# A change to a kernel

A Trainium2 kernel in raw Bass. Each change is traced through the code before it is run; then its result is given, and at the end why.

## The inputs

From the reference program:

~~~python
kernel_name = 'mk_flamingo_gated_d1_seqx_r4_c88f54'
~~~

The reference program's inputs, by name, type and shape:

~~~text
x: float32 [32, 112, 256]
ctx_1024: float32 [32, 375, 256]
g_xattn: float32 [1]
g_ffn: float32 [1]
L0_xattn_Wq: float32 [256, 256]
L0_xattn_bq: float32 [256]
L0_xattn_Wk: float32 [256, 256]
L0_xattn_bk: float32 [256]
L0_xattn_Wv: float32 [256, 256]
L0_xattn_bv: float32 [256]
L0_xattn_Wo: float32 [256, 256]
L0_xattn_bo: float32 [256]
L0_xattn_w1: float32 [64, 3]
L0_xattn_b1: float32 [64]
L0_xattn_w2: float32 [64, 64]
L0_xattn_b2: float32 [64]
L0_xattn_w3: float32 [1, 64]
L0_xattn_b3: float32 [1]
L0_ffn_w_gate: float32 [1024, 256]
L0_ffn_w_up: float32 [1024, 256]
L0_ffn_w_down: float32 [256, 1024]
~~~

## The kernel

This version passes the check below. Parts that the changes do not touch are left out, as marked.

~~~python
import math
from contextlib import ExitStack
import concourse.bass as bass
from concourse import mybir
F32 = mybir.dt.float32
BF16 = mybir.dt.bfloat16
ALU = mybir.AluOpType
ACT = mybir.ActivationFunctionType
AX = mybir.AxisListType
B, SQ, SK, D = 32, 112, 375, 256
H, DK = 16, 16
P = 128
C = D // P
HG = P // DK
KC = 3
KR = SK // KC
VW = 32
F = 1024
FC = F // P
DH = 64
LOG_T_MIN, LOG_T_MAX = math.log(0.1), math.log(10.0)
EPS = 1e-5
ROUND = 1.5 * 2.0 ** 23
FLT_MAX = 3.4028234663852886e38
PARTS = 3
K_STACK = [0, 1, 2, 0, 1, 0]
STACK = len(K_STACK) * DK
MROW = STACK
SLOTS = 8
RING = 4
BACK = 20
LOOP_FROM = 6
TURNS = (B - 2 - LOOP_FROM) // RING
def attention(nc, cst, x_d, ctx_d, qbounce, res, st2):
    es = ExitStack()
    with es:
        def sb(name, shape, dt=F32):
            return es.enter_context(nc.sbuf_tensor(name, shape, dt))
        def ps(name, shape, dt=F32):
            return es.enter_context(nc.psum_tensor(name, shape, dt))
        def sem(name):
            return es.enter_context(nc.semaphore(name))
# ... lines 43 to 49 left out
        ident, identb = sb("ident_sb", [P, P]), sb("identb_sb", [P, P], BF16)
        hmask = sb("hmask_sb", [P, HG])
        tgbo = sb("tgbo", [P, D])
        st1, mv = sb("st1", [SQ, B, 6]), sb("mv", [SQ, B, 2])
        rstd, vpe, sdev = sb("rstd", [SQ, B]), sb("vpe", [SQ, B]), sb("sdev", [SQ, B])
        ctxt = sb("ctxt", [P, RING, C, SK])
        xn, xnt = sb("xn", [SQ, D]), sb("xnt", [P, C, SQ])
# ... lines 57 to 63 left out
        nmp, nmr, nmt = sb("nmp", [SQ, PARTS, H], BF16), sb("nmr", [SQ, H]), sb("nmt", [PARTS * H, SQ], BF16)
# ... lines 65 to 73 left out
        rl, on, onn, ong = sb("rl", [SQ, H]), sb("on", [SQ, D]), sb("onn", [SQ, D]), sb("ong", [SQ, D])
# ... lines 75 to 77 left out
        RIDE, RIDE_M = KC * SQ, (KC + 1) * SQ
        p_o = ps("p_o", [P, H // 4, SQ])
        p_m = ps("p_m", [P, 512])
        s_gate = sem("s_gate")
        s_w, s_x, s_k = sem("s_weights"), sem("s_x_loaded"), sem("s_consts")
        s_ctx = [sem(f"s_ctx{i}") for i in range(RING)]
        s_pre = sem("s_setup_dve")
        s_prp, s_pra = sem("s_setup_pool"), sem("s_setup_act")
        s_xn, s_xt, s_xtc = sem("s_xn"), sem("s_xt"), sem("s_xt_copied")
# ... lines 87 to 95 left out
        s_h1, s_g1, s_h2, s_g2, s_h3, s_lt, s_ltx, s_c = (sem(f"s_mlp_{i}") for i in ("h1", "g1", "h2", "g2", "h3", "logt", "clip", "c"))
# ... lines 97 to 99 left out
        WEIGHTS = 15
        TGBO = 3
        def count(per_batch, n_s, j, extra=0):
            return per_batch * n_s + extra + (RING * per_batch) * j
        def ring_count(per_use, n_s, j, ring=RING):
            return per_use * (n_s // ring + 1) + (RING // ring * per_use) * j
        def pair_count(n_s, j):
            return n_s // 2 + 2 * j
        def held(engine, value):
            return value if isinstance(value, int) else engine.snap(value)
        ORDER = [(0, "K0"), (1, "K1"), (2, "OP"), (3, "H2"), (3, "Q"), (4, "V0"), (5, "V1"), (6, "OB")]
        RIDERS = {0: ["OT"], 1: ["XT", "MT"], 2: ["H1"], 3: ["H3"]}
        def active(piece, n):
            if piece in ("V0", "V1"):
                return 0 <= n < B
            if piece in ("XT", "K0", "K1", "Q"):
                return 0 <= n + 1 < B
            if piece == "MT":
                return 0 <= n - 1 < B
            if piece in ("H1", "H2", "H3"):
                return n % 2 == 0 and 2 <= n <= B
            if piece in ("OT", "OP"):
                return 0 <= n - 4 < B
            return 0 <= n - 3 < B
# ... lines 124 to 135 left out
        def before(piece, n, j):
            names = [q for _, q in ORDER]
            at = names.index(piece)
            while n >= -1:
                at -= 1
                if at < 0:
                    n, at = n - 1, len(names) - 1
                if n >= -1 and active(names[at], n):
                    return emptied(names[at], n, j)
            return None
        def timeline(engine, slot):
            for t in range(-SLOTS, SLOTS * LOOP_FROM):
                slot(t, 0)
            with engine.Fori(0, TURNS) as j:
                for u in range(SLOTS * RING):
                    slot(SLOTS * LOOP_FROM + u, j)
            for t in range(SLOTS * (LOOP_FROM + RING * TURNS), SLOTS * (B + 4)):
                slot(t, 0)
        block = es.enter_context(nc.Block())
        @block.sync
        def _(sp):
            sp.dma_start(res[:, :, :], x_d.rearrange("b s d -> s b d")).then_inc(s_x, 16)
            for i in range(2):
                sp.dma_start(ctxt[:, i], ctx_d[i].rearrange("(c p) k -> p c k", p=P)).then_inc(s_ctx[i], 16)
            for dst, name in ((wq, "wqt"), (wk, "wkt"), (wv, "wvt"), (wo, "wot")):
                sp.dma_start(dst[:, :, :], cst[name].rearrange("(c p) o -> p c o", p=P)).then_inc(s_w, 16)
            for dst, name in ((bq, "bq"), (bk, "bk"), (bv, "bv"), (bo, "bo"), (w2t, "w2t"), (w3b, "w3b"),
                              (b1, "b1"), (b2, "b2"), (b3, "b3"), (gx, "gx")):
                sp.dma_start(dst[:, :], cst[name]).then_inc(s_w, 16)
            sp.dma_start(w1b[:, :, :], cst["w1b"]).then_inc(s_w, 16)
            sp.dma_start(ident[:, :], cst["ident"]).then_inc(s_k, 16)
            sp.dma_start(hmask[:, :], cst["hmask"]).then_inc(s_k, 16)
            def slot(t, j):
                n, p = divmod(t, SLOTS)
                f = n + 1
                if p == 0 and n >= 0 and n + 2 < B:
                    src = ctx_d[held(sp, n + 2 + RING * j)]
                    if n >= 2:
                        sp.wait_ge(s_vmm, count(2, n - 2, j, 2))
                    sp.dma_start(ctxt[:, (n + 2) % RING], src.rearrange("(c p) k -> p c k", p=P)).then_inc(s_ctx[(n + 2) % RING], 16)
                if p == 1 and 0 <= n - 1 < B:
                    b = n - 1
                    sp.wait_ge(s_mtc, count(1, b, j, 1))
                    sp.dma_start(qst[b % RING][MROW:MROW + PARTS], nmt[:, :]).then_inc(s_mrow, 16)
                if p == 4 and f < B:
                    if f >= RING:
                        sp.wait_ge(s_st, count(2 * SLOTS, f - RING, j, 2 * SLOTS))
                        sp.sem_inc(s_gate, 1)
                    sp.wait_ge(s_kp2, count(2, f, j, 2))
                    for i, part in enumerate(K_STACK):
                        for c in range(C):
                            dst = kst[f % RING][i * DK:(i + 1) * DK].rearrange("d (h c) k -> d h c k", c=C)[:, :, c, :]
                            sp.dma_start(dst, kp[:, f % 2, c, part, :]).then_inc(s_kst[f % RING], 16)
                    sp.wait_ge(s_qp2, count(1, f, j, 1))
                    sp.dma_start(qbounce[f % RING].rearrange("r (p c) q -> p r (c q)", c=C),
                                 qp[:, f % 2].rearrange("p r c q -> p r (c q)")).then_inc(s_qd, 16)
                    sp.wait_ge(s_qd, count(16, f, j, 16))
                    for row, first in ((0, 0), (3, 1), (5, 2)):
                        src = qbounce[f % RING][first:PARTS].rearrange("r (d h) q -> (r d) (h q)", d=DK)
                        dst = qst[f % RING][row * DK:(row + PARTS - first) * DK].rearrange("p h q -> p (h q)")
                        sp.dma_start(dst, src).then_inc(s_qst[f % RING], 16)
            timeline(sp, slot)
        @block.gpsimd
        def _(pool):
            for i in range(RING):
                nc.gpsimd.memset(va[i][:, :, :, DK:VW], 1.0).then_inc(s_prp, 1)
                pool.wait_ge(s_prp, 2 * i + 1)
                nc.gpsimd.memset(kst[i][MROW:MROW + PARTS, :, :], 1.0).then_inc(s_prp, 1)
                pool.wait_ge(s_prp, 2 * i + 2)
            def slot(t, j):
                n, p = divmod(t, SLOTS)
                f, m = n + 1, n - 3
                if p == 0 and 0 <= n - 1 < B:
                    b = n - 1
                    src = nm[:, b % RING, :]
                    pool.wait_ge(s_max, count(SLOTS, b, j, SLOTS))
                    if b > 0:
                        pool.wait_ge(s_mt, count(1, b, j))
                    pool.sem_inc(s_gate, 1)
                    nc.gpsimd.tensor_scalar(nmp[:, 0], src, 1.0, 0.0, ALU.mult, ALU.add).then_inc(s_mpx, 1)
                    pool.wait_ge(s_mpx, count(3, b, j, 1))
                    nc.gpsimd.tensor_tensor(nmr[:, :], src, nmp[:, 0], ALU.subtract).then_inc(s_mpx, 1)
                    pool.wait_ge(s_mpx, count(3, b, j, 2))
                    pool.sem_inc(s_gate, 1)
                    nc.gpsimd.tensor_scalar(nmp[:, 1], nmr[:, :], 1.0, 0.0, ALU.mult, ALU.add).then_inc(s_mpx, 1)
                    pool.wait_ge(s_mpx, count(3, b, j, 3))
                    nc.gpsimd.tensor_tensor(nmp[:, 2], nmr[:, :], nmp[:, 1], ALU.subtract).then_inc(s_mp, 1)
                if p in (0, 1) and f < B:
                    c = p
                    pool.wait_ge(s_kr1, count(2, f, j, c + 1))
                    pool.sem_inc(s_gate, 1)
                    nc.gpsimd.tensor_scalar(kp[:, f % 2, c, 1], r1k[:, c], 1.0, 0.0, ALU.mult, ALU.add).then_inc(s_kp1, 1)
                    pool.wait_ge(s_kp1, count(2, f, j, c + 1))
                    nc.gpsimd.tensor_tensor(kp[:, f % 2, c, 2], r1k[:, c], kp[:, f % 2, c, 1], ALU.subtract).then_inc(s_kp2, 1)
                if p == 3 and f < B:
                    pool.wait_ge(s_qr1, count(2, f, j, 2))
                    pool.sem_inc(s_gate, 1)
                    nc.gpsimd.tensor_scalar(qp[:, f % 2, 1], r1q[:, :, :], 1.0, 0.0, ALU.mult, ALU.add).then_inc(s_qp1, 1)
                    pool.wait_ge(s_qp1, count(1, f, j, 1))
                    nc.gpsimd.tensor_tensor(qp[:, f % 2, 0], r1q[:, :, :], qp[:, f % 2, 1], ALU.subtract).then_inc(s_qp2, 1)
                if p == 6 and 0 <= m < B:
                    if m == 0:
                        pool.wait_ge(s_x, 16)
                        pool.wait_ge(s_pre, TGBO)
                    if m > 0:
                        pool.wait_ge(s_x2, count(1, m, j))
                    nc.gpsimd.tensor_tensor(xb[:, :], res[:, m + RING * j, :], tgbo[0:SQ, :], ALU.add).then_inc(s_xb, 1)
                    pool.wait_ge(s_on, count(1, m, j, 1))
                    pool.sem_inc(s_gate, 1)
                    nc.gpsimd.tensor_scalar(onn[:, :], on[:, :], 0.0, -FLT_MAX, ALU.min, ALU.max).then_inc(s_onx, 1)
                    nc.gpsimd.tensor_scalar(on[:, :], on[:, :], FLT_MAX, 0.0, ALU.min, ALU.max).then_inc(s_onx, 1)
                    if m > 0:
                        pool.wait_ge(s_ott, count(1, m, j))
                    pool.wait_ge(s_onx, count(2, m, j, 2))
                    nc.gpsimd.tensor_tensor(ong[:, :], onn[:, :], on[:, :], ALU.add).then_inc(s_ong, 1)
            timeline(pool, slot)
# ... lines 252 to 254 left out
            def chain(ins):
                steps[0] += 1
                ins.then_inc(s_pre, 1)
                dve.wait_ge(s_pre, steps[0])
# ... lines 259 to 315 left out
                    def upto(i):
                        dve.wait_ge(s_fx, 7 * (n // 2 - 1) + i + (7 * 2) * j)
# ... lines 318 to 375 left out
        def _(act):
# ... lines 377 to 380 left out
            def slot(t, j):
# ... lines 382 to 397 left out
                if p == 2 and f < B:
# ... lines 399 to 401 left out
                    for c in range(C):
                        last = nc.scalar.copy(xnt[:, c, :], p_t[c][:, RIDE:RIDE + SQ])
                    last.then_inc(s_xtc, 1)
                if p == 3 and pair:
                    act.wait_ge(s_h2, pair_count(n, j))
                    if n > 2:
                        act.wait_ge(s_h3, pair_count(n, j) - 1)
                    nc.scalar.activation(hid2[:, :], p_m[0:DH, 0:2 * H], ACT.Gelu, bias=b2[:, 0:1]).then_inc(s_g2, 1)
                if 0 <= t - 1 < SLOTS * B:
                    ne, pe_ = divmod(t - 1, SLOTS)
# ... lines 412 to 420 left out
                if 0 <= r < SLOTS * B:
# ... lines 422 to 424 left out
                    for i in range(2):
                        h = 2 * pr + i
                        act.wait_ge(s_st, count(2 * SLOTS, nr, j, h + 1))
                        if h == 0 and nr % 2 == 0:
                            act.wait_ge(s_c, nr // 2 + 1 + 2 * j)
                        nc.scalar.activation(pt[:, (2 * r + i) % 8], p_t[i][0:KR, 0:RIDE].rearrange("k (c q) -> k c q", c=KC), ACT.Exp,
                                             scale=ct[0:KR, nr % RING, h:h + 1]).then_inc(s_e2, 1)
                if p == 2 and pair:
                    act.wait_ge(s_h1, pair_count(n, j))
                    if n > 2:
                        act.wait_ge(s_h2, pair_count(n, j) - 1)
                    nc.scalar.activation(hid1[:, :], p_t[0][0:DH, RIDE:RIDE + 2 * H], ACT.Gelu, bias=b1[:, 0:1]).then_inc(s_g1, 1)
                if p == 3 and pair:
                    act.wait_ge(s_h3, pair_count(n, j))
                    nc.scalar.activation(lt[:, :], p_t[0][:, RIDE:RIDE + 2 * H], ACT.Identity, bias=b3[:, 0:1]).then_inc(s_lt, 1)
                if p == 4 and pair:
                    act.wait_ge(s_ltx, 3 * (n // 2) + 6 * j)
                    r0 = (n - 2) % RING
                    nc.scalar.activation(ct[:, r0:r0 + 2].rearrange("p b h -> p (b h)"), lt2[:, :], ACT.Exp, scale=-1.0).then_inc(s_c, 1)
                if p in (0, 1) and f < B:
                    c = p
# ... lines 446 to 457 left out
                if p == 5 and 0 <= m < B:
                    act.wait_ge(s_pv, count(4, m, j, 4))
                    if m > 0:
                        act.wait_ge(s_ob, count(1, m, j))
                    nc.scalar.copy(oa[:, :, :], p_o[:, :, :]).then_inc(s_oc, 1)
            timeline(act, slot)
        @block.tensor
        def _(pe):
            pe.wait_ge(s_pre, 11)
            def take(piece, n, j):
                free = before(piece, n, j)
                if free is not None:
                    pe.wait_ge(*free)
            def slot(t, j):
                n, p = divmod(t, SLOTS)
                f, m, m4 = n + 1, n - 3, n - 4
                mm = nc.tensor.matmul
                if p == 3 and active("H2", n):
                    take("H2", n, j)
                    pe.wait_ge(s_g1, pair_count(n, j))
                    pe.sem_inc(s_gate, 1)
                    mm(p_m[0:DH, 0:2 * H], w2t[:, :], hid1[:, :], start=True, stop=True).then_inc(s_h2, 1)
                if 0 <= t < SLOTS * B:
                    if p == 0:
# ... lines 482 to 503 left out
                if p == 3 and f < B:
                    take("Q", n, j)
                    pe.wait_ge(s_xtc, count(1, f, j, 1))
                    for c in range(C):
                        for k in range(C):
# ... lines 509 to 527 left out
                if 0 <= r < SLOTS * B:
                    nr, pr = divmod(r, SLOTS)
                    if pr == 0:
                        pe.wait_ge(s_mrow, count(16, nr, j, 16))
                        if nr == 0:
                            pe.wait_ge(s_prp, 2 * RING)
                    for i in range(2):
                        h = 2 * pr + i
# ... lines 536 to 547 left out
                if p == 1 and active("XT", n):
                    pe.wait_ge(s_xn, count(1, f, j, 1))
                    for c in range(C):
                        last = nc.tensor.transpose(p_t[c][:, RIDE:RIDE + SQ], xn[:, c * P:(c + 1) * P], ident[0:SQ, 0:SQ])
                    last.then_inc(s_xt, 1)
                if p == 1 and active("MT", n):
                    pe.wait_ge(s_mp, count(1, n - 1, j, 1))
                    pe.sem_inc(s_gate, 1)
                    nc.tensor.transpose(p_t[0].ap().bitcast(BF16)[0:PARTS * H, 2 * RIDE_M:2 * RIDE_M + SQ], nmp[:, :, :].rearrange("q r h -> q (r h)"),
                                        identb[0:SQ, 0:SQ]).then_inc(s_mt, 1)
                if p == 2 and active("H1", n):
                    pe.wait_ge(s_feat, pair_count(n, j))
# ... lines 560 to 562 left out
                    mm(hp, w1b[0:SQ, 1], nm[:, r0:r0 + 2].rearrange("q b h -> q (b h)"), start=False, stop=False)
                    mm(hp, w1b[0:SQ, 2], fd[:, :], start=False, stop=True).then_inc(s_h1, 1)
                if p == 3 and active("H3", n):
                    pe.wait_ge(s_g2, pair_count(n, j))
                    mm(p_t[0][:, RIDE:RIDE + 2 * H], w3b[:, :], hid2[:, :], start=True, stop=True).then_inc(s_h3, 1)
                g = r - 2
                if 0 <= g < SLOTS * B and g % 2 == 1:
# ... lines 570 to 582 left out
def ffn(nc, cst, res, st2, out_d):
    es = ExitStack()
    with es:
        def sb(name, shape, dt=F32):
            return es.enter_context(nc.sbuf_tensor(name, shape, dt))
        def ps(name, shape, dt=F32):
            return es.enter_context(nc.psum_tensor(name, shape, dt))
        def sem(name):
            return es.enter_context(nc.semaphore(name))
        WC = D * F // P
        wraw = [sb(f"wraw{i}", [P, WC]) for i in range(3)]
        wq8 = [sb(f"wq8_{i}", [P, WC], BF16) for i in range(3)]
        wsum, wtot = sb("wsum", [P, 3]), sb("wtot", [P, 3])
        wscale = sb("wscale", [P, 3])
        ones, identb, ident = sb("ones", [P, P]), sb("identb2", [P, P], BF16), sb("ident2", [P, P])
        gf, tgf, tgd = sb("gf_sb", [P, 1]), sb("tgf", [P, 1]), sb("tgd", [P, 1])
        mv, rstd, vpe, sdev = sb("mv2", [SQ, B, 2]), sb("rstd2", [SQ, B]), sb("vpe2", [SQ, B]), sb("sdev2", [SQ, B])
        xn = [sb(f"fxn{i}", [SQ, D]) for i in range(2)]
        xr = [sb(f"fxr{i}", [SQ, D]) for i in range(2)]
        xq = [sb(f"fxq{i}", [SQ, D], BF16) for i in range(2)]
        xqt = [sb(f"fxqt{i}", [P, C, SQ], BF16) for i in range(2)]
        sc = [sb(f"fsc{i}", [SQ, 12]) for i in range(2)]
        sg = [sb(f"fsg{i}", [SQ, F]) for i in range(2)]
        hh = [sb(f"fh{i}", [SQ, F]) for i in range(2)]
        hr = [sb(f"fhr{i}", [SQ, F]) for i in range(2)]
        hq = [sb(f"fhq{i}", [SQ, F], BF16) for i in range(2)]
        hqt = [sb(f"fhqt{i}", [P, FC, SQ], BF16) for i in range(2)]
        yo = [sb(f"fyo{i}", [SQ, D]) for i in range(2)]
        p_g, p_u = ps("p_g", [P, F]), ps("p_u", [P, F])
        p_xt = ps("p_xt", [P, C, SQ], BF16)
        p_ht = ps("p_ht", [P, FC, SQ], BF16)
        p_y = [ps(f"p_y{i}", [P, 512]) for i in range(2)]
        s_w, s_pre, s_pra, s_prp, s_tot = (sem(f"s_f_{i}") for i in ("weights", "setup_dve", "setup_act", "setup_pool", "wtotals"))
        s_xn, s_sx, s_xr, s_xc, s_xq, s_xt, s_xtc = (sem(f"s_f_{i}") for i in ("xn", "xscale", "xround", "xclip", "xquant", "xt", "xt_copied"))
        s_gu, s_sg, s_h, s_sh, s_hr, s_hc, s_hq = (sem(f"s_f_{i}") for i in ("gateup", "silu", "h", "hscale", "hround", "hclip", "hquant"))
        s_ht, s_htc, s_y, s_yo = (sem(f"s_f_{i}") for i in ("ht", "ht_copied", "down", "y"))
        s_out = [sem("s_f_out0"), sem("s_f_out1")]
        s_gate = sem("s_f_gate")
        block = es.enter_context(nc.Block())
        @block.sync
        def _(sp):
            sp.dma_start(wraw[0][:, :], cst["wgt"].rearrange("(c p) o -> p c o", p=P)).then_inc(s_w, 16)
            sp.dma_start(wraw[1][:, :], cst["wut"].rearrange("(c p) o -> p c o", p=P)).then_inc(s_w, 16)
            sp.dma_start(wraw[2][:, :], cst["wdt"].rearrange("(c p) o -> p c o", p=P)).then_inc(s_w, 16)
            sp.dma_start(ident[:, :], cst["ident"]).then_inc(s_w, 16)
            sp.dma_start(gf[:, :], cst["gf"]).then_inc(s_w, 16)
            with sp.Fori(0, B // 2) as j:
                for i in range(2):
                    sp.wait_ge(s_yo, 2 * j + (i + 1))
                    sp.dma_start(out_d[2 * j + i], yo[i][:, :]).then_inc(s_out[i], 16)
            for i in range(2):
                sp.wait_ge(s_out[i], 16 * (B // 2))
        @block.gpsimd
        def _(pool):
            nc.gpsimd.memset(ones[:, :], 1.0).then_inc(s_prp, 1)
            pool.wait_ge(s_pre, 4)
            for i in range(3):
                nc.gpsimd.tensor_scalar(wraw[i][:, :], wraw[i][:, :], wscale[:, i:i + 1], ROUND, ALU.mult, ALU.add).then_inc(s_prp, 1)
            for i in range(3):
                pool.wait_ge(s_prp, 2 + i)
                nc.gpsimd.tensor_scalar(wraw[i][:, :], wraw[i][:, :], -ROUND, 1.0, ALU.add, ALU.mult).then_inc(s_prp, 1)
            for i in range(3):
                pool.wait_ge(s_prp, 5 + i)
                nc.gpsimd.tensor_scalar(wq8[i][:, :], wraw[i][:, :], 1.0, -1.0, ALU.min, ALU.max).then_inc(s_prp, 1)
            with pool.Fori(0, B // 2) as j:
                for i in range(2):
                    n = 2 * j + i
                    pool.wait_ge(s_xr, n + 1)
                    pool.sem_inc(s_gate, 1)
                    nc.gpsimd.tensor_scalar(xr[i][:, :], xr[i][:, :], ROUND + 127.0, ROUND - 128.0, ALU.min, ALU.max).then_inc(s_xc, 1)
                    pool.wait_ge(s_hr, n + 1)
                    pool.sem_inc(s_gate, 1)
                    nc.gpsimd.tensor_scalar(hr[i][:, :], hr[i][:, :], ROUND + 127.0, ROUND - 128.0, ALU.min, ALU.max).then_inc(s_hc, 1)
        @block.vector
        def _(dve):
            steps = [0]
            def chain(ins):
                steps[0] += 1
                ins.then_inc(s_pre, 1)
                dve.wait_ge(s_pre, steps[0])
            dve.wait_ge(s_w, 80)
            for i in range(3):
                last = nc.vector.tensor_reduce(wsum[:, i:i + 1], wraw[i][:, :], axis=AX.X, op=ALU.add, apply_absolute_value=True)
            chain(last)
            nc.vector.tensor_copy(identb[:, :], ident[:, :])
            dve.wait_ge(s_tot, 1)
            chain(nc.vector.tensor_scalar(wtot[:, :], p_y[0][:, 0:3], 1.0 / (D * F), None, ALU.mult))
            chain(nc.vector.tensor_scalar(wtot[:, :], wtot[:, :], 1e-5, None, ALU.max))
            chain(nc.vector.reciprocal(wscale[:, :], wtot[:, :]))
            dve.wait_ge(s_pra, 1)
            chain(nc.vector.tensor_tensor(tgd[:, :], tgf[:, :], wtot[:, 2:3], ALU.mult))
            for b in range(B):
                last = nc.vector.bn_aggr(mv[:, b], st2[:, b])
            chain(last)
            chain(nc.vector.tensor_scalar(vpe[:, :], mv[:, :, 1], EPS, None, ALU.add))
            dve.wait_ge(s_pra, 2)
            chain(nc.vector.reciprocal(rstd[:, :], sdev[:, :]))
            with dve.Fori(0, B // 2) as j:
                for i in range(2):
                    n = 2 * j + i
                    s = sc[i]
                    nc.vector.tensor_scalar(xn[i][:, :], res[:, n, :], mv[:, n, 0:1], rstd[:, bass.ds(n, 1)], ALU.subtract, ALU.mult).then_inc(s_xn, 1)
                    dve.wait_ge(s_xn, 4 * n + 1)
                    nc.vector.tensor_reduce(s[:, 0:1], xn[i][:, :], axis=AX.X, op=ALU.max, apply_absolute_value=True).then_inc(s_xn, 1)
                    dve.wait_ge(s_xn, 4 * n + 2)
                    nc.vector.tensor_scalar(s[:, 1:2], s[:, 0:1], 1e-5, 1.0 / 127.0, ALU.max, ALU.mult).then_inc(s_xn, 1)
                    dve.wait_ge(s_xn, 4 * n + 3)
                    nc.vector.reciprocal(s[:, 2:3], s[:, 1:2]).then_inc(s_xn, 1)
                    nc.vector.tensor_scalar(s[:, 4:6], wtot[0:SQ, 0:2], s[:, 1:2], None, ALU.mult).then_inc(s_sx, 1)
                    dve.wait_ge(s_xc, n + 1)
                    nc.vector.tensor_scalar(xq[i][:, :], xr[i][:, :], -ROUND, None, ALU.add).then_inc(s_xq, 1)
                    dve.wait_ge(s_xt, n + 1)
                    nc.vector.tensor_copy(xqt[i][:, :, :], p_xt[:, :, :]).then_inc(s_xtc, 1)
                    dve.wait_ge(s_sg, n + 1)
                    nc.vector.scalar_tensor_tensor(out=hh[i][:, :], in0=p_u[0:SQ, :], scalar=s[:, 5:6], in1=sg[i][:, :],
                                                   op0=ALU.mult, op1=ALU.mult).then_inc(s_h, 1)
                    dve.wait_ge(s_h, 3 * n + 1)
                    nc.vector.tensor_reduce(s[:, 6:7], hh[i][:, :], axis=AX.X, op=ALU.max, apply_absolute_value=True).then_inc(s_h, 1)
                    dve.wait_ge(s_h, 3 * n + 2)
                    nc.vector.tensor_scalar(s[:, 7:8], s[:, 6:7], 1e-5, 1.0 / 127.0, ALU.max, ALU.mult).then_inc(s_h, 1)
                    dve.wait_ge(s_h, 3 * n + 3)
                    nc.vector.reciprocal(s[:, 8:9], s[:, 7:8]).then_inc(s_sh, 1)
                    nc.vector.tensor_scalar(s[:, 9:10], tgd[0:SQ, :], s[:, 7:8], None, ALU.mult)
                    dve.wait_ge(s_hc, n + 1)
                    nc.vector.tensor_scalar(hq[i][:, :], hr[i][:, :], -ROUND, None, ALU.add).then_inc(s_hq, 1)
                    dve.wait_ge(s_ht, n + 1)
                    nc.vector.tensor_copy(hqt[i][:, :, :], p_ht[:, :, :]).then_inc(s_htc, 1)
                    dve.wait_ge(s_y, n + 1)
                    dve.wait_ge(s_out[i], 16 * j)
                    nc.vector.scalar_tensor_tensor(out=yo[i][:, :], in0=p_y[i][0:SQ, 0:D], scalar=s[:, 9:10], in1=res[:, n, :],
                                                   op0=ALU.mult, op1=ALU.add).then_inc(s_yo, 1)
        @block.scalar
        def _(act):
            act.wait_ge(s_w, 80)
            nc.scalar.activation(tgf[:, :], gf[:, :], ACT.Tanh).then_inc(s_pra, 1)
            act.wait_ge(s_pre, 7)
            nc.scalar.activation(sdev[:, :], vpe[:, :], ACT.Sqrt).then_inc(s_pra, 1)
            with act.Fori(0, B // 2) as j:
                for i in range(2):
                    n = 2 * j + i
                    act.wait_ge(s_xn, 4 * n + 4)
                    nc.scalar.activation(xr[i][:, :], xn[i][:, :], ACT.Copy, scale=sc[i][:, 2:3], bias=ROUND).then_inc(s_xr, 1)
                    act.wait_ge(s_gu, n + 1)
                    act.wait_ge(s_sx, n + 1)
                    nc.scalar.activation(sg[i][:, :], p_g[0:SQ, :], ACT.Silu, scale=sc[i][:, 4:5]).then_inc(s_sg, 1)
                    act.wait_ge(s_sh, n + 1)
                    nc.scalar.activation(hr[i][:, :], hh[i][:, :], ACT.Copy, scale=sc[i][:, 8:9], bias=ROUND).then_inc(s_hr, 1)
        @block.tensor
        def _(pe):
            pe.wait_ge(s_pre, 1)
            pe.wait_ge(s_prp, 1)
            nc.tensor.matmul(p_y[0][:, 0:3], ones[:, :], wsum[:, :], start=True, stop=True).then_inc(s_tot, 1)
            pe.wait_ge(s_prp, 10)
            pe.wait_ge(s_pre, 2)
            with pe.Fori(0, B // 2) as j:
                for i in range(2):
                    n = 2 * j + i
                    pe.wait_ge(s_xq, n + 1)
                    for c in range(C):
                        last = nc.tensor.transpose(p_xt[:, c, :], xq[i][:, c * P:(c + 1) * P], identb[0:SQ, 0:SQ])
                    last.then_inc(s_xt, 1)
                    pe.wait_ge(s_xtc, n + 1)
                    for w, dst in ((0, p_g), (1, p_u)):
                        for hf in range(2):
                            for k in range(C):
                                last = nc.tensor.matmul(dst[0:SQ, hf * 512:(hf + 1) * 512], xqt[i][:, k, :],
                                                        wq8[w][:, k * F + hf * 512:k * F + (hf + 1) * 512], start=(k == 0), stop=(k == C - 1))
                    last.then_inc(s_gu, 1)
                    pe.wait_ge(s_hq, n + 1)
                    for c in range(FC):
                        last = nc.tensor.transpose(p_ht[:, c, :], hq[i][:, c * P:(c + 1) * P], identb[0:SQ, 0:SQ])
                    last.then_inc(s_ht, 1)
                    pe.wait_ge(s_htc, n + 1)
                    for k in range(FC):
                        last = nc.tensor.matmul(p_y[i][0:SQ, 0:D], hqt[i][:, k, :], wq8[2][:, k * D:(k + 1) * D], start=(k == 0), stop=(k == FC - 1))
                    last.then_inc(s_y, 1)
def gated_block(nc, x_d, ctx_d, cst, out_d):
    qbounce = nc.dram_tensor("qbounce", (RING, PARTS, DK * H, SQ), BF16).ap()
    with nc.sbuf_tensor("res", [SQ, B, D], F32) as res, nc.sbuf_tensor("st2", [SQ, B, 6], F32) as st2:
        attention(nc, cst, x_d, ctx_d, qbounce, res, st2)
        ffn(nc, cst, res, st2, out_d)
def kernel(x, ctx_1024, g_xattn, g_ffn, L0_xattn_Wq, L0_xattn_bq, L0_xattn_Wk, L0_xattn_bk, L0_xattn_Wv, L0_xattn_bv,
# ... lines 765 to 769 left out
    def rows(a, n=P):
        a = np.asarray(a).reshape(-1)
        return np.broadcast_to(a, (n, a.size))
    def by_tile(w):
        w = np.asarray(w)
        return w.reshape(HG, C, DK, -1).transpose(1, 2, 0, 3).reshape(D, -1)
    arrays = {
# ... lines 777 to 786 left out
        "ident": np.eye(P, dtype=np.float32), "hmask": np.tile(np.eye(HG, dtype=np.float32), (DK, 1)),
# ... lines 788 to 790 left out
    aps = {k[:-5]: nc.dram_tensor(k, a.shape, mybir.dt.from_np(a.dtype), kind="ExternalInput").ap() for k, a in arrays.items()}
    out = nc.dram_tensor("out_dram", (B, SQ, D), F32, kind="ExternalOutput").ap()
# ... lines 793 to 795 left out
~~~

## The check

Each version is built for the chip and then run in the instruction-level simulator with its race detector on. The run must end, and the outputs must be finite and agree with the reference within bounds. A version can fail by a data race, a semaphore race, a deadlock, NaN or inf, wrong values, a read of memory that it has not written, or a refusal by the build. The simulator fills memory that was never written with NaN and refuses most reads of bytes that still belong to an earlier tile.

## Change 1, to the kernel above

~~~diff
--- before.py
+++ after.py
@@ -590,6 +590,7 @@
         def sem(name):
             return es.enter_context(nc.semaphore(name))
         WC = D * F // P
+        HF = F // 2
         wraw = [sb(f"wraw{i}", [P, WC]) for i in range(3)]
         wq8 = [sb(f"wq8_{i}", [P, WC], BF16) for i in range(3)]
         wsum, wtot = sb("wsum", [P, 3]), sb("wtot", [P, 3])
@@ -597,165 +598,250 @@
         ones, identb, ident = sb("ones", [P, P]), sb("identb2", [P, P], BF16), sb("ident2", [P, P])
         gf, tgf, tgd = sb("gf_sb", [P, 1]), sb("tgf", [P, 1]), sb("tgd", [P, 1])
         mv, rstd, vpe, sdev = sb("mv2", [SQ, B, 2]), sb("rstd2", [SQ, B]), sb("vpe2", [SQ, B]), sb("sdev2", [SQ, B])
+        nmr = sb("nmr2", [SQ, B])
+        xmax, xsc, xinv, gus = sb("xmax", [SQ, B]), sb("xsc", [SQ, B]), sb("xinv", [SQ, B]), sb("gus", [SQ, B, 2])
+        hmax, hsc, hinv, ysc = sb("hmax", [SQ, B]), sb("hsc", [SQ, B]), sb("hinv", [SQ, B]), sb("ysc", [SQ, B])
         xn = [sb(f"fxn{i}", [SQ, D]) for i in range(2)]
         xr = [sb(f"fxr{i}", [SQ, D]) for i in range(2)]
         xq = [sb(f"fxq{i}", [SQ, D], BF16) for i in range(2)]
         xqt = [sb(f"fxqt{i}", [P, C, SQ], BF16) for i in range(2)]
-        sc = [sb(f"fsc{i}", [SQ, 12]) for i in range(2)]
         sg = [sb(f"fsg{i}", [SQ, F]) for i in range(2)]
         hh = [sb(f"fh{i}", [SQ, F]) for i in range(2)]
         hr = [sb(f"fhr{i}", [SQ, F]) for i in range(2)]
         hq = [sb(f"fhq{i}", [SQ, F], BF16) for i in range(2)]
         hqt = [sb(f"fhqt{i}", [P, FC, SQ], BF16) for i in range(2)]
         yo = [sb(f"fyo{i}", [SQ, D]) for i in range(2)]
-        p_g, p_u = ps("p_g", [P, F]), ps("p_u", [P, F])
+        p_g, p_u = ([ps(f"p_{n}{i}", [P, HF]) for i in range(2)] for n in "gu")
         p_xt = ps("p_xt", [P, C, SQ], BF16)
         p_ht = ps("p_ht", [P, FC, SQ], BF16)
         p_y = [ps(f"p_y{i}", [P, 512]) for i in range(2)]
         s_w, s_pre, s_pra, s_prp, s_tot = (sem(f"s_f_{i}") for i in ("weights", "setup_dve", "setup_act", "setup_pool", "wtotals"))
-        s_xn, s_sx, s_xr, s_xc, s_xq, s_xt, s_xtc = (sem(f"s_f_{i}") for i in ("xn", "xscale", "xround", "xclip", "xquant", "xt", "xt_copied"))
-        s_gu, s_sg, s_h, s_sh, s_hr, s_hc, s_hq = (sem(f"s_f_{i}") for i in ("gateup", "silu", "h", "hscale", "hround", "hclip", "hquant"))
+        s_xn, s_xmx, s_xsc, s_xinv, s_xr, s_xq, s_xt, s_xtc = (sem(f"s_f_{i}") for i in (
+            "xn", "xmax", "xscale", "xinverse", "xround", "xquant", "xt", "xt_copied"))
+        s_g, s_u, s_sg, s_h, s_hmx, s_hsc, s_hinv, s_hr, s_hq = (sem(f"s_f_{i}") for i in (
+            "gated", "up", "silu", "h", "hmax", "hscale", "hinverse", "hround", "hquant"))
         s_ht, s_htc, s_y, s_yo = (sem(f"s_f_{i}") for i in ("ht", "ht_copied", "down", "y"))
         s_out = [sem("s_f_out0"), sem("s_f_out1")]
-        s_gate = sem("s_f_gate")
+        s_gate = sem("s_ffn_gate")
+        XN, XMAX, XROUND, XT, GU, SILU, MUL, HROUND, HT, HTC, DOWN, OUT = 5, 4, 3, 2, 1, 1, 0, -1, -2, -2, -2, -3
+        FIRST, LAST = -XN, B - OUT
+        FROM = 3
+        TURNS2 = (B - XN - FROM) // 2
+        def timeline(engine, slot):
+            for s in range(FIRST, FROM):
+                slot(s, 0)
+            with engine.Fori(0, TURNS2) as j:
+                for u in range(2):
+                    slot(FROM + u, 2 * j)
+            for s in range(FROM + 2 * TURNS2, LAST):
+                slot(s, 0)
         block = es.enter_context(nc.Block())
         @block.sync
         def _(sp):
-            sp.dma_start(wraw[0][:, :], cst["wgt"].rearrange("(c p) o -> p c o", p=P)).then_inc(s_w, 16)
-            sp.dma_start(wraw[1][:, :], cst["wut"].rearrange("(c p) o -> p c o", p=P)).then_inc(s_w, 16)
-            sp.dma_start(wraw[2][:, :], cst["wdt"].rearrange("(c p) o -> p c o", p=P)).then_inc(s_w, 16)
+            for i, name in enumerate(("wgt", "wut", "wdt")):
+                sp.dma_start(wraw[i][:, :], cst[name].rearrange("(c p) o -> p c o", p=P)).then_inc(s_w, 16)
             sp.dma_start(ident[:, :], cst["ident"]).then_inc(s_w, 16)
             sp.dma_start(gf[:, :], cst["gf"]).then_inc(s_w, 16)
-            with sp.Fori(0, B // 2) as j:
-                for i in range(2):
-                    sp.wait_ge(s_yo, 2 * j + (i + 1))
-                    sp.dma_start(out_d[2 * j + i], yo[i][:, :]).then_inc(s_out[i], 16)
+            def slot(s, o):
+                n = s + OUT
+                if 0 <= n < B:
+                    out = out_d[n + o]
+                    sp.wait_ge(s_yo, n + 1 + o)
+                    sp.dma_start(out, yo[n % 2][:, :]).then_inc(s_out[n % 2], 16)
+            timeline(sp, slot)
             for i in range(2):
                 sp.wait_ge(s_out[i], 16 * (B // 2))
         @block.gpsimd
         def _(pool):
             nc.gpsimd.memset(ones[:, :], 1.0).then_inc(s_prp, 1)
-            pool.wait_ge(s_pre, 4)
-            for i in range(3):
-                nc.gpsimd.tensor_scalar(wraw[i][:, :], wraw[i][:, :], wscale[:, i:i + 1], ROUND, ALU.mult, ALU.add).then_inc(s_prp, 1)
-            for i in range(3):
-                pool.wait_ge(s_prp, 2 + i)
-                nc.gpsimd.tensor_scalar(wraw[i][:, :], wraw[i][:, :], -ROUND, 1.0, ALU.add, ALU.mult).then_inc(s_prp, 1)
-            for i in range(3):
-                pool.wait_ge(s_prp, 5 + i)
-                nc.gpsimd.tensor_scalar(wq8[i][:, :], wraw[i][:, :], 1.0, -1.0, ALU.min, ALU.max).then_inc(s_prp, 1)
-            with pool.Fori(0, B // 2) as j:
-                for i in range(2):
-                    n = 2 * j + i
-                    pool.wait_ge(s_xr, n + 1)
-                    pool.sem_inc(s_gate, 1)
-                    nc.gpsimd.tensor_scalar(xr[i][:, :], xr[i][:, :], ROUND + 127.0, ROUND - 128.0, ALU.min, ALU.max).then_inc(s_xc, 1)
-                    pool.wait_ge(s_hr, n + 1)
-                    pool.sem_inc(s_gate, 1)
-                    nc.gpsimd.tensor_scalar(hr[i][:, :], hr[i][:, :], ROUND + 127.0, ROUND - 128.0, ALU.min, ALU.max).then_inc(s_hc, 1)
         @block.vector
         def _(dve):
-            steps = [0]
-            def chain(ins):
-                steps[0] += 1
+            def chain(ins, value):
                 ins.then_inc(s_pre, 1)
-                dve.wait_ge(s_pre, steps[0])
-            dve.wait_ge(s_w, 80)
-            for i in range(3):
-                last = nc.vector.tensor_reduce(wsum[:, i:i + 1], wraw[i][:, :], axis=AX.X, op=ALU.add, apply_absolute_value=True)
-            chain(last)
-            nc.vector.tensor_copy(identb[:, :], ident[:, :])
-            dve.wait_ge(s_tot, 1)
-            chain(nc.vector.tensor_scalar(wtot[:, :], p_y[0][:, 0:3], 1.0 / (D * F), None, ALU.mult))
-            chain(nc.vector.tensor_scalar(wtot[:, :], wtot[:, :], 1e-5, None, ALU.max))
-            chain(nc.vector.reciprocal(wscale[:, :], wtot[:, :]))
-            dve.wait_ge(s_pra, 1)
-            chain(nc.vector.tensor_tensor(tgd[:, :], tgf[:, :], wtot[:, 2:3], ALU.mult))
+                dve.wait_ge(s_pre, value)
             for b in range(B):
                 last = nc.vector.bn_aggr(mv[:, b], st2[:, b])
-            chain(last)
-            chain(nc.vector.tensor_scalar(vpe[:, :], mv[:, :, 1], EPS, None, ALU.add))
+            chain(last, 1)
+            chain(nc.vector.tensor_scalar(vpe[:, :], mv[:, :, 1], EPS, None, ALU.add), 2)
+            dve.wait_ge(s_pra, 1)
+            chain(nc.vector.reciprocal(rstd[:, :], sdev[:, :]), 3)
+            chain(nc.vector.scalar_tensor_tensor(out=nmr[:, :], in0=mv[:, :, 0], scalar=-1.0, in1=rstd[:, :], op0=ALU.mult, op1=ALU.mult), 4)
+            for i in range(3):
+                dve.wait_ge(s_w, 16 * (i + 1))
+                last = nc.vector.tensor_reduce(wsum[:, i:i + 1], wraw[i][:, :], axis=AX.X, op=ALU.add, apply_absolute_value=True)
+            chain(last, 5)
+            dve.wait_ge(s_tot, 1)
+            chain(nc.vector.tensor_scalar(wtot[:, :], p_y[0][:, 0:3], 1.0 / (D * F), None, ALU.mult), 6)
+            chain(nc.vector.tensor_scalar(wtot[:, :], wtot[:, :], 1e-5, None, ALU.max), 7)
+            chain(nc.vector.reciprocal(wscale[:, :], wtot[:, :]), 8)
+            dve.wait_ge(s_w, 80)
+            nc.vector.tensor_copy(identb[:, :], ident[:, :])
             dve.wait_ge(s_pra, 2)
-            chain(nc.vector.reciprocal(rstd[:, :], sdev[:, :]))
-            with dve.Fori(0, B // 2) as j:
-                for i in range(2):
-                    n = 2 * j + i
-                    s = sc[i]
-                    nc.vector.tensor_scalar(xn[i][:, :], res[:, n, :], mv[:, n, 0:1], rstd[:, bass.ds(n, 1)], ALU.subtract, ALU.mult).then_inc(s_xn, 1)
-                    dve.wait_ge(s_xn, 4 * n + 1)
-                    nc.vector.tensor_reduce(s[:, 0:1], xn[i][:, :], axis=AX.X, op=ALU.max, apply_absolute_value=True).then_inc(s_xn, 1)
-                    dve.wait_ge(s_xn, 4 * n + 2)
-                    nc.vector.tensor_scalar(s[:, 1:2], s[:, 0:1], 1e-5, 1.0 / 127.0, ALU.max, ALU.mult).then_inc(s_xn, 1)
-                    dve.wait_ge(s_xn, 4 * n + 3)
-                    nc.vector.reciprocal(s[:, 2:3], s[:, 1:2]).then_inc(s_xn, 1)
-                    nc.vector.tensor_scalar(s[:, 4:6], wtot[0:SQ, 0:2], s[:, 1:2], None, ALU.mult).then_inc(s_sx, 1)
-                    dve.wait_ge(s_xc, n + 1)
-                    nc.vector.tensor_scalar(xq[i][:, :], xr[i][:, :], -ROUND, None, ALU.add).then_inc(s_xq, 1)
-                    dve.wait_ge(s_xt, n + 1)
-                    nc.vector.tensor_copy(xqt[i][:, :, :], p_xt[:, :, :]).then_inc(s_xtc, 1)
-                    dve.wait_ge(s_sg, n + 1)
-                    nc.vector.scalar_tensor_tensor(out=hh[i][:, :], in0=p_u[0:SQ, :], scalar=s[:, 5:6], in1=sg[i][:, :],
-                                                   op0=ALU.mult, op1=ALU.mult).then_inc(s_h, 1)
-                    dve.wait_ge(s_h, 3 * n + 1)
-                    nc.vector.tensor_reduce(s[:, 6:7], hh[i][:, :], axis=AX.X, op=ALU.max, apply_absolute_value=True).then_inc(s_h, 1)
-                    dve.wait_ge(s_h, 3 * n + 2)
-                    nc.vector.tensor_scalar(s[:, 7:8], s[:, 6:7], 1e-5, 1.0 / 127.0, ALU.max, ALU.mult).then_inc(s_h, 1)
-                    dve.wait_ge(s_h, 3 * n + 3)
-                    nc.vector.reciprocal(s[:, 8:9], s[:, 7:8]).then_inc(s_sh, 1)
-                    nc.vector.tensor_scalar(s[:, 9:10], tgd[0:SQ, :], s[:, 7:8], None, ALU.mult)
-                    dve.wait_ge(s_hc, n + 1)
-                    nc.vector.tensor_scalar(hq[i][:, :], hr[i][:, :], -ROUND, None, ALU.add).then_inc(s_hq, 1)
-                    dve.wait_ge(s_ht, n + 1)
-                    nc.vector.tensor_copy(hqt[i][:, :, :], p_ht[:, :, :]).then_inc(s_htc, 1)
-                    dve.wait_ge(s_y, n + 1)
-                    dve.wait_ge(s_out[i], 16 * j)
-                    nc.vector.scalar_tensor_tensor(out=yo[i][:, :], in0=p_y[i][0:SQ, 0:D], scalar=s[:, 9:10], in1=res[:, n, :],
-                                                   op0=ALU.mult, op1=ALU.add).then_inc(s_yo, 1)
+            chain(nc.vector.tensor_tensor(tgd[:, :], tgf[:, :], wtot[:, 2:3], ALU.mult), 9)
+            for i in range(3):
+                dve.wait_ge(s_pra, 3 + i)
+                chain(nc.vector.tensor_scalar(wq8[i][:, :], wraw[i][:, :], -ROUND, 1.0, ALU.add, ALU.min), 10 + 2 * i)
+                chain(nc.vector.tensor_scalar(wq8[i][:, :], wq8[i][:, :], -1.0, None, ALU.max), 11 + 2 * i)
+            def slot(s, o):
+                n = s + MUL
+                if 0 <= n < B:
+                    for hf in range(2):
+                        dve.wait_ge(s_sg, 2 * n + hf + 1 + 2 * o)
+                        dve.wait_ge(s_u, 2 * n + hf + 1 + 2 * o)
+                        if hf == 0 and n >= 2:
+                            dve.wait_ge(s_hr, n - 1 + o)
+                        nc.vector.scalar_tensor_tensor(out=hh[n % 2][:, hf * HF:(hf + 1) * HF], in0=p_u[hf][0:SQ, :], scalar=gus[:, n + o, 1:2],
+                                                       in1=sg[n % 2][:, hf * HF:(hf + 1) * HF], op0=ALU.mult, op1=ALU.mult).then_inc(s_h, 1)
+                n = s + XMAX
+                if 0 <= n < B:
+                    dve.wait_ge(s_xn, n + 1 + o)
+                    nc.vector.tensor_reduce(xmax[:, bass.ds(n + o, 1)], xn[n % 2][:, :], axis=AX.X, op=ALU.max, apply_absolute_value=True).then_inc(s_xmx, 1)
+                n = s + MUL
+                if 0 <= n < B:
+                    dve.wait_ge(s_h, 2 * n + 2 + 2 * o)
+                    nc.vector.tensor_reduce(hmax[:, bass.ds(n + o, 1)], hh[n % 2][:, :], axis=AX.X, op=ALU.max, apply_absolute_value=True).then_inc(s_hmx, 1)
+                n = s + XMAX
+                if 0 <= n < B:
+                    dve.wait_ge(s_xmx, n + 1 + o)
+                    nc.vector.tensor_scalar(xsc[:, bass.ds(n + o, 1)], xmax[:, bass.ds(n + o, 1)], 1e-5, 1.0 / 127.0, ALU.max, ALU.mult).then_inc(s_xsc, 1)
+                n = s + MUL
+                if 0 <= n < B:
+                    dve.wait_ge(s_hmx, n + 1 + o)
+                    nc.vector.tensor_scalar(hsc[:, bass.ds(n + o, 1)], hmax[:, bass.ds(n + o, 1)], 1e-5, 1.0 / 127.0, ALU.max, ALU.mult).then_inc(s_hsc, 1)
+                n = s + XMAX
+                if 0 <= n < B:
+                    dve.wait_ge(s_xsc, n + 1 + o)
+                    nc.vector.tensor_scalar(gus[:, n + o, :], wtot[0:SQ, 0:2], xsc[:, bass.ds(n + o, 1)], None, ALU.mult)
+                    nc.vector.reciprocal(xinv[:, bass.ds(n + o, 1)], xsc[:, bass.ds(n + o, 1)]).then_inc(s_xinv, 1)
+                n = s + MUL
+                if 0 <= n < B:
+                    dve.wait_ge(s_hsc, n + 1 + o)
+                    nc.vector.tensor_tensor(ysc[:, bass.ds(n + o, 1)], tgd[0:SQ, :], hsc[:, bass.ds(n + o, 1)], ALU.mult)
+                    nc.vector.reciprocal(hinv[:, bass.ds(n + o, 1)], hsc[:, bass.ds(n + o, 1)]).then_inc(s_hinv, 1)
+                n = s + HROUND
+                if 0 <= n < B:
+                    dve.wait_ge(s_hr, n + 1 + o)
+                    if n >= 2:
+                        dve.wait_ge(s_ht, n - 1 + o)
+                    nc.vector.tensor_scalar(hq[n % 2][:, :], hr[n % 2][:, :], -ROUND, 127.0, ALU.add, ALU.min).then_inc(s_hq, 1)
+                n = s + XROUND
+                if 0 <= n < B:
+                    dve.wait_ge(s_xr, n + 1 + o)
+                    if n >= 2:
+                        dve.wait_ge(s_xt, n - 1 + o)
+                    nc.vector.tensor_scalar(xq[n % 2][:, :], xr[n % 2][:, :], -ROUND, 127.0, ALU.add, ALU.min).then_inc(s_xq, 1)
+                n = s + OUT
+                if 0 <= n < B:
+                    dve.wait_ge(s_y, n + 1 + o)
+                    if n >= 2:
+                        dve.wait_ge(s_out[n % 2], 16 * (n // 2) + 8 * o)
+                    nc.vector.scalar_tensor_tensor(out=yo[n % 2][:, :], in0=p_y[n % 2][0:SQ, 0:D], scalar=ysc[:, bass.ds(n + o, 1)],
+                                                   in1=res[:, n + o, :], op0=ALU.mult, op1=ALU.add).then_inc(s_yo, 1)
+            timeline(dve, slot)
         @block.scalar
         def _(act):
+            act.wait_ge(s_pre, 2)
+            nc.scalar.activation(sdev[:, :], vpe[:, :], ACT.Sqrt).then_inc(s_pra, 1)
             act.wait_ge(s_w, 80)
             nc.scalar.activation(tgf[:, :], gf[:, :], ACT.Tanh).then_inc(s_pra, 1)
-            act.wait_ge(s_pre, 7)
-            nc.scalar.activation(sdev[:, :], vpe[:, :], ACT.Sqrt).then_inc(s_pra, 1)
-            with act.Fori(0, B // 2) as j:
-                for i in range(2):
-                    n = 2 * j + i
-                    act.wait_ge(s_xn, 4 * n + 4)
-                    nc.scalar.activation(xr[i][:, :], xn[i][:, :], ACT.Copy, scale=sc[i][:, 2:3], bias=ROUND).then_inc(s_xr, 1)
-                    act.wait_ge(s_gu, n + 1)
-                    act.wait_ge(s_sx, n + 1)
-                    nc.scalar.activation(sg[i][:, :], p_g[0:SQ, :], ACT.Silu, scale=sc[i][:, 4:5]).then_inc(s_sg, 1)
-                    act.wait_ge(s_sh, n + 1)
-                    nc.scalar.activation(hr[i][:, :], hh[i][:, :], ACT.Copy, scale=sc[i][:, 8:9], bias=ROUND).then_inc(s_hr, 1)
+            act.wait_ge(s_pre, 8)
+            for i in range(3):
+                nc.scalar.activation(wraw[i][:, :], wraw[i][:, :], ACT.Copy, scale=wscale[:, i:i + 1], bias=ROUND).then_inc(s_pra, 1)
+            def slot(s, o):
+                n = s + XROUND
+                if 0 <= n < B:
+                    act.wait_ge(s_xinv, n + 1 + o)
+                    if n >= 2:
+                        act.wait_ge(s_xq, n - 1 + o)
+                    act.sem_inc(s_gate, 1)
+                    nc.scalar.activation(xr[n % 2][:, :], xn[n % 2][:, :], ACT.Copy, scale=xinv[:, bass.ds(n + o, 1)], bias=ROUND).then_inc(s_xr, 1)
+                n = s + XN
+                if 0 <= n < B:
+                    if n >= 2:
+                        act.wait_ge(s_xr, n - 1 + o)
+                    act.sem_inc(s_gate, 1)
+                    nc.scalar.activation(xn[n % 2][:, :], res[:, n + o, :], ACT.Identity, scale=rstd[:, bass.ds(n + o, 1)],
+                                         bias=nmr[:, bass.ds(n + o, 1)]).then_inc(s_xn, 1)
+                n = s + HROUND
+                if 0 <= n < B:
+                    act.wait_ge(s_hinv, n + 1 + o)
+                    if n >= 2:
+                        act.wait_ge(s_hq, n - 1 + o)
+                    act.sem_inc(s_gate, 1)
+                    nc.scalar.activation(hr[n % 2][:, :], hh[n % 2][:, :], ACT.Copy, scale=hinv[:, bass.ds(n + o, 1)], bias=ROUND).then_inc(s_hr, 1)
+                n = s + HTC
+                if 0 <= n < B:
+                    act.wait_ge(s_ht, n + 1 + o)
+                    if n >= 2:
+                        act.wait_ge(s_y, n - 1 + o)
+                    nc.scalar.copy(hqt[n % 2][:, :, :], p_ht[:, :, :]).then_inc(s_htc, 1)
+                n = s + XT
+                if 0 <= n < B:
+                    act.wait_ge(s_xt, n + 1 + o)
+                    if n >= 2:
+                        act.wait_ge(s_u, 2 * n - 2 + 2 * o)
+                    nc.scalar.copy(xqt[n % 2][:, :, :], p_xt[:, :, :]).then_inc(s_xtc, 1)
+                n = s + SILU
+                if 0 <= n < B:
+                    for hf in range(2):
+                        act.wait_ge(s_g, 2 * n + hf + 1 + 2 * o)
+                        if n >= 2 and hf == 0:
+                            act.wait_ge(s_h, 2 * n - 2 + 2 * o)
+                        act.sem_inc(s_gate, 1)
+                        nc.scalar.activation(sg[n % 2][:, hf * HF:(hf + 1) * HF], p_g[hf][0:SQ, :], ACT.Silu, scale=gus[:, n + o, 0:1]).then_inc(s_sg, 1)
+            timeline(act, slot)
         @block.tensor
         def _(pe):
-            pe.wait_ge(s_pre, 1)
+            pe.wait_ge(s_pre, 5)
             pe.wait_ge(s_prp, 1)
             nc.tensor.matmul(p_y[0][:, 0:3], ones[:, :], wsum[:, :], start=True, stop=True).then_inc(s_tot, 1)
-            pe.wait_ge(s_prp, 10)
-            pe.wait_ge(s_pre, 2)
-            with pe.Fori(0, B // 2) as j:
-                for i in range(2):
-                    n = 2 * j + i
-                    pe.wait_ge(s_xq, n + 1)
+            pe.wait_ge(s_pre, 9)
+            def product(dst, wm, lhs, hf):
+                for k in range(C):
+                    last = nc.tensor.matmul(dst[0:SQ, :], lhs[:, k, :], wq8[wm][:, k * F + hf * HF:k * F + (hf + 1) * HF],
+                                            start=(k == 0), stop=(k == C - 1))
+                return last
+            def slot(s, o):
+                n = s + HT
+                if 0 <= n < B:
+                    pe.wait_ge(s_hq, n + 1 + o)
+                    if n > 0:
+                        pe.wait_ge(s_htc, n + o)
+                    for c in range(FC):
+                        last = nc.tensor.transpose(p_ht[:, c, :], hq[n % 2][:, c * P:(c + 1) * P], identb[0:SQ, 0:SQ])
+                    last.then_inc(s_ht, 1)
+                n = s + XT
+                if 0 <= n < B:
+                    pe.wait_ge(s_xq, n + 1 + o)
+                    if n > 0:
+                        pe.wait_ge(s_xtc, n + o)
                     for c in range(C):
-                        last = nc.tensor.transpose(p_xt[:, c, :], xq[i][:, c * P:(c + 1) * P], identb[0:SQ, 0:SQ])
+                        last = nc.tensor.transpose(p_xt[:, c, :], xq[n % 2][:, c * P:(c + 1) * P], identb[0:SQ, 0:SQ])
                     last.then_inc(s_xt, 1)
-                    pe.wait_ge(s_xtc, n + 1)
-                    for w, dst in ((0, p_g), (1, p_u)):
-                        for hf in range(2):
-                            for k in range(C):
-                                last = nc.tensor.matmul(dst[0:SQ, hf * 512:(hf + 1) * 512], xqt[i][:, k, :],
-                                                        wq8[w][:, k * F + hf * 512:k * F + (hf + 1) * 512], start=(k == 0), stop=(k == C - 1))
-                    last.then_inc(s_gu, 1)
-                    pe.wait_ge(s_hq, n + 1)
-                    for c in range(FC):
-                        last = nc.tensor.transpose(p_ht[:, c, :], hq[i][:, c * P:(c + 1) * P], identb[0:SQ, 0:SQ])
-                    last.then_inc(s_ht, 1)
-                    pe.wait_ge(s_htc, n + 1)
+                n = s + GU
+                if 0 <= n < B:
+                    pe.wait_ge(s_xtc, n + 1 + o)
+                    if n == 0:
+                        pe.wait_ge(s_pre, 13)
+                    for hf in range(2):
+                        if n > 0:
+                            pe.wait_ge(s_sg, 2 * n + hf - 1 + 2 * o)
+                        product(p_g[hf], 0, xqt[n % 2], hf).then_inc(s_g, 1)
+                    for hf in range(2):
+                        if n > 0:
+                            pe.wait_ge(s_h, 2 * n + hf - 1 + 2 * o)
+                        product(p_u[hf], 1, xqt[n % 2], hf).then_inc(s_u, 1)
+                n = s + DOWN
+                if 0 <= n < B:
+                    pe.wait_ge(s_htc, n + 1 + o)
+                    if n == 0:
+                        pe.wait_ge(s_pre, 15)
+                    if n >= 2:
+                        pe.wait_ge(s_yo, n - 1 + o)
                     for k in range(FC):
-                        last = nc.tensor.matmul(p_y[i][0:SQ, 0:D], hqt[i][:, k, :], wq8[2][:, k * D:(k + 1) * D], start=(k == 0), stop=(k == FC - 1))
+                        last = nc.tensor.matmul(p_y[n % 2][0:SQ, 0:D], hqt[n % 2][:, k, :], wq8[2][:, k * D:(k + 1) * D], start=(k == 0), stop=(k == FC - 1))
                     last.then_inc(s_y, 1)
+            timeline(pe, slot)
 def gated_block(nc, x_d, ctx_d, cst, out_d):
     qbounce = nc.dram_tensor("qbounce", (RING, PARTS, DK * H, SQ), BF16).ap()
     with nc.sbuf_tensor("res", [SQ, B, D], F32) as res, nc.sbuf_tensor("st2", [SQ, B, 6], F32) as st2:
~~~

### Trace

1. Hunks in order.
 - Names: `HF` = 512, whole-core columns `nmr`, `xmax`, `xsc`, `xinv`, `gus`, `hmax`, `hsc`, `hinv`, `ysc`. `sc` goes. `p_g`, `p_u` become two one-bank tensors each. Semaphores are renamed, and a skewed `timeline` is added.
 - sync: stores of `yo[n % 2]`, signalling `s_out[n % 2]`.
 - gpsimd: only the `ones` memset remains.
 - vector: new setup counts 1 to 15 on `s_pre`; slots with MUL, XMAX, HROUND, XROUND, OUT.
 - scalar: `wraw` rounding, then XROUND, XN, HROUND, HTC, XT, SILU.
 - tensor: HT, XT, GU, DOWN.

2. Banks. `p_g` takes 2 of 512 fp32, `p_u` 2, `p_xt` 1 (448 bytes), `p_ht` 1 (8*112*2 = 1792 bytes), `p_y` 2. The total is 8, which fits. SBUF growth is a few small columns per partition.

3. Setup counts. DVE: aggregate 1, `vpe` 2; ACT waits 2 and writes `sdev` (`s_pra` 1); `rstd` 3, `nmr` 4, `wsum` 5. PE waits 5 and raises `s_tot`. DVE continues with 6, 7, 8. ACT waits 8 and rounds `wraw` (`s_pra` 3, 4, 5). DVE `tgd` is 9 after `s_pra` 2, which is Tanh. The three `wq8` pairs give 10 to 15. PE needs 13 before gate/up (`wq8[0]`, `wq8[1]`) and 15 before down (`wq8[2]`). `identb` is written before step 9, which PE awaits. Everything matches and there is no cycle.

4. Is the arithmetic preserved after the clips shrink? Weights: subtract ROUND, min 1, then `ALU.max` with -1 in a second chained pass. Activations: the scale is the absolute maximum over 127, so rounded values stay near -127 to 127 and the lower clip at -128 is not needed. `nmr` = -mean*rstd serves as the Identity bias. Values hold.

5. Timeline range. `FIRST` = -5, `LAST` = 35, `TURNS2` = (32-5-3)//2 = 12. Prologue s = -5..2; loop s = 3, 4 with `o` = 0, 2, ..., 22, covering 3..26; tail 27..34. XN reaches n + o = 9 + 22 = 31, then the guard stops it. Coverage is complete.

6. Deadlock? Slot s on DVE starts with MUL(s), needing SILU(s) and GU(s) from slot s-1. GU(s) needs the XT copy from slot s-2, which needs `s_xq` from slot s-3. ACT XROUND(s+3) needs `s_xinv` from DVE slot s-1; XMAX(s+4) on DVE needs XN from ACT slot s-1. ACT HROUND(s-1) needs `s_hinv` from DVE slot s-1, and DVE HROUND(s-1) then needs ACT in slot s. HT(s-2) on PE needs `s_hq` from DVE slot s-1. OUT(s-3) needs DOWN from PE slot s-1. Every edge goes back a slot or forward along an order that closes, so there is no cycle.

7. The conditions `if n >= 2` use the trace-time `n`, without `o`. In the loop, s is only 3 or 4. Which pieces have n below 2 there? MUL n = 3, 4; SILU 4, 5; XT 5, 6; XROUND 6, 7; XN 8, 9; HROUND 2, 3: all keep their waits. HTC and DOWN have n = 1, 2, so the odd batches lose the wait. OUT has n = 0, 1, so both lose it. The `n > 0` tests for HT (1, 2), XT and GU hold.

8. HTC at u = 0: `hqt[1]` for batch 3 is written without `act.wait_ge(s_y, n - 1 + o)`. It does wait `s_ht` >= 4, raised by the transposes of batch 3 in PE slot 5, behind DOWN(1) in PE slot 3. The Trainium skill's TensorE page states matmuls start and complete in program order, and transposes are matmuls. DOWN(1)'s reads are finished, so this closes.

9. DOWN at u = 0: `p_y[1]` for batch 3 (slot 5) lacks `s_yo` >= 2. Does anything else order OUT(1), the DVE read in slot 4? `s_hq` >= 4 does not, since hq(3) is issued before OUT(1) in slot 4. But PE slot 5 runs GU(6) before DOWN(3), and its second `p_u` half waits `s_h` >= 2*6+1-1 = 12. That is the second half of MUL(5), on DVE in slot 5, after OUT(1) on the strict FIFO DVE queue. The missing wait is covered by that path.

10. OUT: `yo[0]` for batch 2. In the loop, `if n >= 2:` guards `dve.wait_ge(s_out[n % 2], 16 * (n // 2) + 8 * o)`. With u = 0, n = 0, so the wait is never emitted for any turn. Turn 0 (`o` = 0): DVE writes `yo[0]`, `s_yo` = 1, and sync starts the DMA of batch 0 reading `yo[0]`, raising `s_out[0]` on completion. Turn 1 (`o` = 2): DVE waits only `s_y` >= 3 for batch 2 and writes `yo[0]` again. The old code had `dve.wait_ge(s_out[i], 16 * j)` here, which would ask for 16.

11. Could another chain show that the store finished? `s_out` is waited on only in this guarded line and after sync's timeline, in the final `sp.wait_ge(s_out[i], 16 * (B // 2))`. DOWN's `s_yo` wait shows that DVE wrote `yo`, not that the DMA read it. The DMA page names the completion semaphore as the evidence that a transfer has landed; issue on the sync queue is not completion. No engine feeding DVE waits for the store, so nothing orders the read of `yo[0]` by the batch 0 DMA with the batch 2 write. The same holds for `yo[1]` with batches 1 and 3, and on to batch 23. In the tail n = 24 gives `s_out[0]` >= 192, which is consistent but far too late.

12. Remaining buffers. `xn`: XN waits `s_xr`, and the xmax reduction preceded `s_xinv`. `gus` is written before the reciprocal that raises `s_xinv`, slots ahead of SILU. `xqt` waits `s_u` 2n-2, after all products of n-2. `hh` waits `s_hr`, `sg` waits `s_h`, and `hq` and `xq` wait their transposes. These close.

13. Weighing. Setup, banks, arithmetic and wait cycles close; two of the three kinds of dropped wait are covered by other paths. The `yo` reuse is not covered on any schedule: the write of batch 2 has no order with the store of batch 0. The forecast is a data race on `yo[0]` in the second loop turn, before any value comparison.

Verdict before the run: it fails with a data race (chance of passing: 4 in 100).

### Result

The version failed with a semaphore race.

~~~text
SemaphoreRace: DVE (I-6478) waits for semaphore $168 s_f_weights >= 16, which can be met by SP (I-6384) (incremented it to 16) and also by SP (I-6388) (incremented it to 80): on hardware the wait may pass after either.
~~~

## Trying a fix

The message says that DVE's wait for `s_f_weights` >= 16 can be met by SP (I-6384), which took it to 16, or by SP (I-6388), which took it to 80. SP issues five DMAs onto `s_w` without a wait: three weights, `ident`, `gf`. Their increments are unordered, so 16, 32 or 48 does not prove that `wraw[i]` landed. The changed line `dve.wait_ge(s_w, 16 * (i + 1))` replaced a wait for 80. Only 80 counts all five, so that wait must precede the reductions; it needs no new semaphores. Steps 10 and 11 hold as well: `FROM = 3` traces OUT with `n` 0 and 1, dropping its `s_out` wait; HTC and DOWN lose theirs for `n` 1. Starting the loop at 5 gives every piece `n` >= 2 and restores them.

~~~diff
--- before.py
+++ after.py
@@ -626,5 +626,5 @@
         XN, XMAX, XROUND, XT, GU, SILU, MUL, HROUND, HT, HTC, DOWN, OUT = 5, 4, 3, 2, 1, 1, 0, -1, -2, -2, -2, -3
         FIRST, LAST = -XN, B - OUT
-        FROM = 3
+        FROM = 5
         TURNS2 = (B - XN - FROM) // 2
         def timeline(engine, slot):
@@ -668,5 +668,5 @@
             chain(nc.vector.scalar_tensor_tensor(out=nmr[:, :], in0=mv[:, :, 0], scalar=-1.0, in1=rstd[:, :], op0=ALU.mult, op1=ALU.mult), 4)
             for i in range(3):
-                dve.wait_ge(s_w, 16 * (i + 1))
+                dve.wait_ge(s_w, 80)
                 last = nc.vector.tensor_reduce(wsum[:, i:i + 1], wraw[i][:, :], axis=AX.X, op=ALU.add, apply_absolute_value=True)
             chain(last, 5)
~~~

A wait for 80 leaves no uncounted increment on `s_w`. With `FROM = 5`, `TURNS2` is 11, the loop covers slots 5 to 26, and the tail still starts at 27. OUT then waits for 16 before batches 2 and 3, also ordering later `s_out` increments. Slot parity stays the same, and every wait points to an earlier slot or earlier work in the same slot. The risk is two more unrolled slots, a newly emitted register wait, or another hidden fault. Chance of passing: 85 in 100.

The patched version passed the check.

The pass confirms that waiting for 80 before each reduction removes the reported semaphore race; the patched version was not run on a chip. The patch cures the fault. It gives up starting on one weight before the other two, `ident` and `gf` have landed, and leaves the later wait for 80 redundant. `FROM = 5` passed in the same run and was never tested alone, so that hunk is consistent with the check but not proven by it.

## Why change 1 failed

The deciding rule is in the message and in the DMA page of the Trainium skill: DMAs do not complete in issue order, up to 16 engines each post +1, and transfers in flight on one semaphore can fill each other's count. Before the change, DVE waited for the full total ahead of the reductions, so the order of arrival did not matter.

With a partial count, DVE could reduce a `wraw[0]` that has not fully landed, giving wrong `wsum` and weight scales. A chip would be exposed to the same harm; no chip run shows it.

The trace in hindsight. Step 3 went wrong. It counted `s_pre`, `s_pra` and `s_tot`, wrote that everything matches, and never tested `dve.wait_ge(s_w, 16 * (i + 1))`. Step 1 did not list it under vector either. Five unordered `.then_inc(s_w, 16)` on one semaphore, with the wait for 80 moved below the reductions that read `wraw`, showed the fault before the run. Step 11 applied completion-order care to `yo` but not here.

The finding of step 10 stands by the code: with `FROM = 3` the `s_out` wait is never emitted in the loop. It is a second fault, which no run reported. Step 13 ranked it first although the weight waits come in setup. Its statement that setup closes was false for the same reason as step 3, and its forecast of a data race on `yo[0]` named neither the kind nor the place of the reported fault. In the patched version OUT has n = 2 and 3 in the loop, so `if n >= 2:` emits the wait on every turn, and `8 * o` advances it by 16 per turn.

To carry over. When a wait for the total of several DMAs on one semaphore is split into waits for partial counts, check that something orders those DMAs; otherwise each transfer waited for separately needs its own semaphore.
